# Attention inner loop regrouped by key block: four heads' weighted values and row sums accumulated per key, with the shared-expert filler work rescheduled to match

A Trainium2 kernel in raw Bass for eight cores, reviewed for correctness before it was run.

## The reference

~~~python
import numpy as np
import jax
import jax.numpy as jnp
def _softmax(x, axis=-1):
    return jax.nn.softmax(x, axis=axis)
def _gelu(x):
    return jax.nn.gelu(x, approximate=True)
def _silu(x):
    return jax.nn.silu(x)
def _sigmoid(x):
    return jax.nn.sigmoid(x)
def _layernorm(x, axis=-1, eps=1e-5):
    m = jnp.mean(x, axis=axis, keepdims=True)
    v = jnp.var(x, axis=axis, keepdims=True)
    return (x - m) / jnp.sqrt(v + eps)
def _scatter_add(tgt, idx, src, axis=0):
    return tgt.at[idx].add(src)
def _segment_sum(src, seg, n):
    return jax.ops.segment_sum(src, seg, n)
kernel_name = 'mk_prb_d1_jaxref_1024_f3efc2'
def setup_inputs(seed: int = 0):
    np.random.seed(seed)
    _w = jnp.asarray
    def _L0_attn_setup():
        import jax, jax.numpy as jnp
        import numpy as np
        NUM_HEADS = 16
        DIM = 1024
        HARMONICS = 32
        B, L = (2, 2048)
        def holo_linear(x, basis, phase, amp):
            resonance = jnp.einsum('bli,hi->blh', x, basis)
            w = amp * jnp.cos(phase)
            return jnp.einsum('blh,oh->blo', resonance, w)
        key = jax.random.key(seed)
        ks = jax.random.split(key, 13)
        two_pi = 2.0 * np.pi
        def make_proj(k0, k1):
            basis = jax.random.normal(k0, (HARMONICS, DIM), dtype=jnp.float32)
            basis = basis / jnp.linalg.norm(basis, axis=1, keepdims=True)
            phase = jax.random.normal(k1, (DIM, HARMONICS), dtype=jnp.float32) * two_pi
            amp = jnp.ones((DIM, HARMONICS), dtype=jnp.float32) / HARMONICS
            return (basis, phase, amp)
        x = jax.random.normal(ks[0], (B, L, DIM), dtype=jnp.float32)
        bq, pq, aq = make_proj(ks[1], ks[2])
        bk, pk, ak = make_proj(ks[3], ks[4])
        bv, pv, av = make_proj(ks[5], ks[6])
        bo, po, ao = make_proj(ks[7], ks[8])
        return {'x': x, 'basis_q': bq, 'phase_q': pq, 'amp_q': aq, 'basis_k': bk, 'phase_k': pk, 'amp_k': ak, 'basis_v': bv, 'phase_v': pv, 'amp_v': av, 'basis_o': bo, 'phase_o': po, 'amp_o': ao}
    _L0_attn_in = _L0_attn_setup()
    def _L0_ffn_setup():
        import jax, jax.numpy as jnp
        import numpy as np
        B, S, D = (1, 2048, 1024)
        E, K, F = (8, 2, 1408)
        NS = 2
        SCALE = 2.5
        def _swiglu_mlp(x, wg, wu, wd):
            return jax.nn.silu(x @ wg) * (x @ wu) @ wd
        key = jax.random.key(seed)
        ks = jax.random.split(key, 8)
        s = 0.02
        return {'hidden_states': jax.random.normal(ks[0], (B, S, D), jnp.float32), 'gate_w': jax.random.normal(ks[1], (E, D), jnp.float32) * s, 'w_gate': jax.random.normal(ks[2], (E, D, F), jnp.float32) * s, 'w_up': jax.random.normal(ks[3], (E, D, F), jnp.float32) * s, 'w_down': jax.random.normal(ks[4], (E, F, D), jnp.float32) * s, 'sw_gate': jax.random.normal(ks[5], (D, F * NS), jnp.float32) * s, 'sw_up': jax.random.normal(ks[6], (D, F * NS), jnp.float32) * s, 'sw_down': jax.random.normal(ks[7], (F * NS, D), jnp.float32) * s}
    _L0_ffn_in = _L0_ffn_setup()
    _d = {
        "L0_attn_x": _L0_attn_in["x"],
        "L0_attn_basis_q": _L0_attn_in["basis_q"],
        "L0_attn_phase_q": _L0_attn_in["phase_q"],
        "L0_attn_amp_q": _L0_attn_in["amp_q"],
        "L0_attn_basis_k": _L0_attn_in["basis_k"],
        "L0_attn_phase_k": _L0_attn_in["phase_k"],
        "L0_attn_amp_k": _L0_attn_in["amp_k"],
        "L0_attn_basis_v": _L0_attn_in["basis_v"],
        "L0_attn_phase_v": _L0_attn_in["phase_v"],
        "L0_attn_amp_v": _L0_attn_in["amp_v"],
        "L0_attn_basis_o": _L0_attn_in["basis_o"],
        "L0_attn_phase_o": _L0_attn_in["phase_o"],
        "L0_attn_amp_o": _L0_attn_in["amp_o"],
        "L0_ffn_gate_w": _L0_ffn_in["gate_w"],
        "L0_ffn_w_gate": _L0_ffn_in["w_gate"],
        "L0_ffn_w_up": _L0_ffn_in["w_up"],
        "L0_ffn_w_down": _L0_ffn_in["w_down"],
        "L0_ffn_sw_gate": _L0_ffn_in["sw_gate"],
        "L0_ffn_sw_up": _L0_ffn_in["sw_up"],
        "L0_ffn_sw_down": _L0_ffn_in["sw_down"],
    }
    _x0 = _d["L0_attn_x"]
    _d["L0_attn_x"] = jax.random.normal(jax.random.fold_in(jax.random.key(seed), 1), (8, 2048, 1024), dtype=_x0.dtype)
    del _x0
    return _d
def reference(L0_attn_x, L0_attn_basis_q, L0_attn_phase_q, L0_attn_amp_q, L0_attn_basis_k, L0_attn_phase_k, L0_attn_amp_k, L0_attn_basis_v, L0_attn_phase_v, L0_attn_amp_v, L0_attn_basis_o, L0_attn_phase_o, L0_attn_amp_o, L0_ffn_gate_w, L0_ffn_w_gate, L0_ffn_w_up, L0_ffn_w_down, L0_ffn_sw_gate, L0_ffn_sw_up, L0_ffn_sw_down):
    def _L0_attn_ref(x, basis_q, phase_q, amp_q, basis_k, phase_k, amp_k, basis_v, phase_v, amp_v, basis_o, phase_o, amp_o):
        import jax, jax.numpy as jnp
        import numpy as np
        NUM_HEADS = 16
        DIM = 1024
        HARMONICS = 32
        B, L = (2, 2048)
        def holo_linear(x, basis, phase, amp):
            resonance = jnp.einsum('bli,hi->blh', x, basis)
            w = amp * jnp.cos(phase)
            return jnp.einsum('blh,oh->blo', resonance, w)
        Bsz, Ls, C = x.shape
        head_dim = C // NUM_HEADS
        scale = head_dim ** (-0.5)
        def split_heads(t):
            return t.reshape(Bsz, Ls, NUM_HEADS, head_dim).transpose(0, 2, 1, 3)
        q = split_heads(holo_linear(x, basis_q, phase_q, amp_q))
        k = split_heads(holo_linear(x, basis_k, phase_k, amp_k))
        v = split_heads(holo_linear(x, basis_v, phase_v, amp_v))
        attn = jnp.einsum('bhqd,bhkd->bhqk', q, k) * scale
        attn = jax.nn.softmax(attn, axis=-1)
        out = jnp.einsum('bhqk,bhkd->bhqd', attn, v)
        out = out.transpose(0, 2, 1, 3).reshape(Bsz, Ls, C)
        return holo_linear(out, basis_o, phase_o, amp_o)
    def _L0_ffn_ref(hidden_states, gate_w, w_gate, w_up, w_down, sw_gate, sw_up, sw_down):
        import jax, jax.numpy as jnp
        import numpy as np
        B, S, D = (1, 2048, 1024)
        E, K, F = (8, 2, 1408)
        NS = 2
        SCALE = 2.5
        def _swiglu_mlp(x, wg, wu, wd):
            return jax.nn.silu(x @ wg) * (x @ wu) @ wd
        identity = hidden_states
        x = hidden_states.reshape(-1, hidden_states.shape[-1])
        T = x.shape[0]
        logits = x.astype(jnp.float32) @ gate_w.astype(jnp.float32).T
        scores = jax.nn.softmax(logits, axis=-1)
        topk_w, topk_i = jax.lax.top_k(scores, K)
        topk_w = topk_w / (topk_w.sum(-1, keepdims=True) + 1e-20) * SCALE
        combine = jnp.zeros((T, E), jnp.float32).at[jnp.arange(T)[:, None], topk_i].set(topk_w)
        g = jax.nn.silu(jnp.einsum('td,edf->etf', x, w_gate)) * jnp.einsum('td,edf->etf', x, w_up)
        expert_out = jnp.einsum('etf,efd->etd', g, w_down)
        y = jnp.einsum('te,etd->td', combine, expert_out).astype(x.dtype)
        y = y.reshape(identity.shape)
        return y + _swiglu_mlp(identity, sw_gate, sw_up, sw_down)
    x = L0_attn_x
    xn = _layernorm(x, axis=-1)
    x = x + _L0_attn_ref(xn, L0_attn_basis_q, L0_attn_phase_q, L0_attn_amp_q, L0_attn_basis_k, L0_attn_phase_k, L0_attn_amp_k, L0_attn_basis_v, L0_attn_phase_v, L0_attn_amp_v, L0_attn_basis_o, L0_attn_phase_o, L0_attn_amp_o) + _L0_ffn_ref(xn, L0_ffn_gate_w, L0_ffn_w_gate, L0_ffn_w_up, L0_ffn_w_down, L0_ffn_sw_gate, L0_ffn_sw_up, L0_ffn_sw_down)
    return x
~~~

## The kernel before

This version passed the check below.

Parts that the change does not touch are left out, as marked.

~~~python
import numpy as np
from contextlib import ExitStack
import concourse.bass as bass
import concourse.mybir as mybir
from concourse.bass_utils import run_bass_kernel_spmd
F32 = mybir.dt.float32
BF16 = mybir.dt.bfloat16
I32 = mybir.dt.int32
AF = mybir.ActivationFunctionType
ALU = mybir.AluOpType
AX = mybir.AxisListType.X
T = 2048
D = 1024
NC8 = 8
NT = 16
NTG = 4
NHEAD = 16
HARM = 32
E = 8
NFM = 11
NMOE = E * NFM
NFS = 22
NHID = NMOE + NFS
GSZ = 4
BIG = 100.0
EPS_LN = 1e-5
TWO_PI = 6.283185307179586
HALF_PI = 1.5707963267948966
INV_2PI = 1.0 / TWO_PI
PI_LO = 3.1415925
FBLK = ((0, 512), (512, 512), (1024, 384))
MT = NT
NEAR = 5
WPIECES = ((0, 1), (2, 3), (4,), (5,))
NG = NHEAD // 4
STEPS = [(qb, g, kc, pr) for qb in range(NTG) for g in range(NG)
         for kc in range(NT) for pr in range(2)]
NSTEP = len(STEPS)
NUNIT = NFS * NTG
FILL0, FILL1 = 2, 500
RK_UNIT = 4
WDA = 8
def blocks_done(s):
    return max(0, min(4 * NUNIT, (s + 1 - FILL0) * 4 * NUNIT // (FILL1 - FILL0)))
def step_of(q):
    return min(s for s in range(NSTEP) if blocks_done(s) > q)
def units_at(s, part):
    return [q // 4 for q in range(blocks_done(s - 1), blocks_done(s)) if q % 4 == part]
C_BQ, C_BK, C_BV, C_BO, C_GW, C_PH, C_AM, NPAR = 0, 256, 512, 768, 1024, 1088, 2112, 3136
SEM_NAMES = (
    "g_iota", "d_par", "v_self", "v_const", "v_cwred", "a_sin", "v_params", "v_w",
    "t_m", "v_m", "dx0", "dx1", "dx2", "dx3", "v_bn", "a_sd", "v_nb", "a_xn", "v_xnh", "g_xnl",
    "dxn0", "dxn1",
    "t_th", "t_tl", "a_fm", "a_xl", "t_g8", "v_lg", "t_k", "v_k", "t_rq", "a_rq",
    "t_qp", "a_qp", "v_cm", "t_cm", "v_mval", "t_bb", "v_bias",
    "v_sub", "a_exps", "v_comb", "v_mask", "t_rk", "v_rk", "v_addr", "v_nt", "d_ls", "d_list", "v_idx",
    "t_st", "a_exp", "t_pv", "v_pv", "v_rn", "t_ro", "a_ro",
    "dws0", "dws1", "dwd", "t_xg", "a_th", "v_h", "t_xu", "v_gl",
    "dxa", "dxb", "t_dn", "v_o", "doa", "dob",
    "t_g", "t_u", "t_gt", "t_x0", "t_x1", "t_y", "a_si", "a_x0", "a_x1", "a_y",
    "v_g", "v_gt", "v_y", "d_g00", "d_g01", "d_g1", "d_g2", "g_scd",
    "dwg0", "dwg1", "dwu0", "dwu1", "dwd0", "dwd1",
) + tuple(f"d_gr{b}_{e}" for b in range(2) for e in range(8)) + tuple(f"d_sc_{e}" for e in range(8))
def build_nc():
    nc = bass.Bass("TRN2", target_bir_lowering=False)
    x_h = nc.dram_tensor("x", [T, D], F32, kind="ExternalInput")
    par_h = nc.dram_tensor("par", [128, NPAR], F32, kind="ExternalInput")
    w_gate_h = nc.dram_tensor("w_gate", [E, D, 1408], F32, kind="ExternalInput")
    w_up_h = nc.dram_tensor("w_up", [E, D, 1408], F32, kind="ExternalInput")
    w_down_h = nc.dram_tensor("w_down", [E, 1408, D], F32, kind="ExternalInput")
    sw_gate_h = nc.dram_tensor("sw_gate", [D, 2816], F32, kind="ExternalInput")
    sw_up_h = nc.dram_tensor("sw_up", [D, 2816], F32, kind="ExternalInput")
    sw_down_h = nc.dram_tensor("sw_down", [2816, D], F32, kind="ExternalInput")
    out_h = nc.dram_tensor("out", [T, D], F32, kind="ExternalOutput")
    xn_d = nc.dram_tensor("xn_d", [T, D], BF16, kind="Internal")
    list_d = nc.dram_tensor("list_d", [128 * 128, 2], F32, kind="Internal")
    def sb(name, shape, dtype, stack, side=None):
        if side is None:
            return stack.enter_context(nc.sbuf_tensor(name, shape, dtype))
        return stack.enter_context(nc.sbuf_tensor(name, shape, dtype, side=side))
    def pt(name, shape, dtype, stack):
        return stack.enter_context(nc.psum_tensor(name, shape, dtype))
# ... lines 83 to 88 left out
    triu = sb("triu", [128, 128], BF16, so)
    ones_sq = sb("ones_sq", [128, 128], BF16, so)
    slot_addr = sb("slot_addr", [128, 128], I32, so)
    slot_ent = sb("slot_ent", [128, 256], F32, so)
# ... lines 93 to 99 left out
    w_am = sb("w_am", [32, 512], BF16, st1)
    basq = sb("basq", [128, NC8 * HARM], BF16, st1)
    bask4 = sb("bask4", [128, NC8 * 128], BF16, st1)
    baso4 = sb("baso4", [128, NC8 * 128], BF16, st1)
# ... lines 104 to 119 left out
    nbias = [sb(f"nbias{b}", [128, 1], F32, st1) for b in range(2)]
    resq = [sb(f"resq{b}", [HARM, 512], BF16, st1) for b in range(2)]
    colmax = sb("colmax", [128, 20], F32, st1)
    cm2 = sb("cm2", [128, 2], F32, st1)
# ... lines 124 to 166 left out
    st_a = ExitStack()
    qp = sb("qp", [128, NG * T], BF16, st_a)
    resk4 = sb("resk4", [128, T], BF16, st_a)
    resv = sb("resv", [128, NT * HARM], BF16, st_a)
    gt4 = sb("gt4", [128, NG * 128], BF16, st_a)
    p_sb = [sb(f"p_sb{b}", [128, 1024], BF16, st_a) for b in range(4)]
    r_sb = sb("r_sb", [128, 512], F32, st_a)
    z_sb = sb("z_sb", [128, 512], F32, st_a)
    rz = sb("rz", [128, 512], F32, st_a)
    th = [sb(f"th{b}", [128, 512], F32, st_a) for b in range(2)]
    hg = [sb(f"hg{b}", [128, 512], F32, st_a) for b in range(2)]
    st2p = ExitStack()
    p_s = [pt(f"p_s{b}", [128, 1024], F32, st2p) for b in range(2)]
    p_pv = [pt(f"p_pv{b}", [128, 512], F32, st2p) for b in range(2)]
    p_f = [pt(f"p_f{b}", [128, 512], F32, st2p) for b in range(2)]
    st2p.close()
# ... lines 183 to 223 left out
    def expert_tiles(eng, e, count, tile, rest):
# ... lines 225 to 237 left out
        def far_tiles():
# ... lines 239 to 250 left out
            for n in range(NEAR + 1, MT):
                nc.switch_bb(at(f"r{n}"))
                rest(n)
                eng.br(at("join"))
        return far_tiles
    def far_tail(eng, far):
        done = f"{eng.engine.name}_end"
# ... lines 258 to 261 left out
    def tile_counts(eng):
        regs = [eng.alloc_register(f"nt{e}_{eng.engine.name}") for e in range(E)]
        for e in range(E):
            eng.reg_load(regs[e], ntile[0:1, e:e + 1])
        return regs
    def slot_col(th, e, t, w=1):
        return th[:, (e * MT + t) * w:(e * MT + t + 1) * w]
    def weight_piece(e, j):
        b = e % 2
        if j < 4:
            dst, src = (weg[b], w_gate_h) if j < 2 else (weu[b], w_up_h)
            c0 = (j % 2) * 4
            return (dst.ap()[:, c0 * 1408:(c0 + 4) * 1408].rearrange("p (c f) -> p c f", c=4),
                    src[e, c0 * 128:(c0 + 4) * 128, :].rearrange("(c p) f -> p c f", p=128))
        f0, f1 = (0, 6) if j == 4 else (6, NFM)
        return (wed[b].ap()[:, f0 * D:f1 * D].rearrange("p (c f) -> p c f", c=f1 - f0),
                w_down_h[e, f0 * 128:f1 * 128, :].rearrange("(c p) f -> p c f", p=128))
    def wd_chunk(f):
        return (wd_a, f * D) if f < WDA else (wd_b, (f - WDA) * D)
    def tensor_program(te, S):
        def head_matrices():
            te.wait_ge(S["v_w"], 1)
            te.wait_ge(S["v_k"], 1)
            for half in range(2):
                if half == 1:
                    te.wait_ge(S["t_m"], 1)
                r0 = 64 * half
                for h in range(half, NHEAD, 2):
                    c = h // 2
                    te.matmul(p_q[0][0:32, h * 32:(h + 1) * 32],
                              w_bf[r0:r0 + 64, c * 32:(c + 1) * 32],
                              w_bf[r0:r0 + 64, 256 + c * 32:256 + (c + 1) * 32],
                              start=True, stop=True)
                for h in range(half, NHEAD, 2):
                    c, q = h // 2, 32 * (h % 4)
                    mm = te.matmul(p_q[1][q:q + 32, (h // 4) * 128:(h // 4 + 1) * 128],
                                   w_bf[r0:r0 + 64, 512 + c * 32:512 + (c + 1) * 32],
                                   baso4[r0:r0 + 64, c * 128:(c + 1) * 128],
                                   start=True, stop=True)
                mm.then_inc(S["t_m"], 1)
        def logits_and_v(i):
            te.wait_ge(S["a_fm"], i + 1)
            te.wait_ge(S["a_xl"], i + 1)
            if i >= 2:
                te.wait_ge(S["v_lg"], i - 1)
            elif i == 0:
                te.wait_ge(S["v_params"], 1)
            for c in range(NC8):
# ... lines 310 to 322 left out
        def project_q(tg):
# ... lines 324 to 327 left out
            for c in range(NC8):
                mm = te.matmul(p_q[1][0:HARM, :], basq[:, c * HARM:(c + 1) * HARM],
                               fm(xnh_fm, c, tg), start=(c == 0), stop=(c == NC8 - 1))
            mm.then_inc(S["t_rq"], 1)
            te.wait_ge(S["a_rq"], tg + 1)
            te.wait_ge(S["v_k"], tg + 1)
            for g in range(NG):
                if g >= 2:
                    te.wait_ge(S["a_qp"], 4 * tg + g - 1)
                te.matmul(p_q[g % 2][:, :], w_am[:, g * 128:(g + 1) * 128], resq[tg % 2][:, :],
                          start=True, stop=True).then_inc(S["t_qp"], 1)
        for i in range(NT):
            b = i % 2
            te.wait_ge(S["v_xnh"], i + 1)
# ... lines 342 to 346 left out
            mm.then_inc(S["t_th"], 1)
            te.wait_ge(S["g_xnl"], i + 1)
            if i >= 2:
                te.wait_ge(S["a_xl"], i - 1)
            for c in range(NC8):
                mm = te.transpose(p_tl[b][:, c * 128:(c + 1) * 128],
                                  xnl_tm[b][:, c * 128:(c + 1) * 128], ident_bf[:])
            mm.then_inc(S["t_tl"], 1)
            if i >= 1:
                logits_and_v(i - 1)
            if i >= 4 and i % 4 == 0:
                project_k(i // 4 - 1)
            if i == 6:
                head_matrices()
            if i >= 7 and i % 4 == 3:
                project_q((i - 7) // 4)
        logits_and_v(NT - 1)
        project_k(NTG - 1)
        project_q(NTG - 1)
        te.wait_ge(S["v_cm"], 1)
        te.wait_ge(S["v_lg"], NT)
        for k in range(2):
            mm = te.transpose(p_g8[0][0:1, k * 128:(k + 1) * 128], cm2[:, k:k + 1], ident_f[:])
        mm.then_inc(S["t_cm"], 1)
        te.wait_ge(S["v_mval"], 1)
        te.matmul(p_g8[0][:, 256:257], onesrow[:], mval[:],
                  start=True, stop=True).then_inc(S["t_bb"], 1)
        te.wait_ge(S["v_bias"], 1)
        te.wait_ge(S["a_qp"], NG * NTG)
        def scores(s):
            qb, g, kc, pr = STEPS[s]
            if s >= 2:
                te.wait_ge(S["a_exp"], s - 1)
            for j in range(2):
                r0 = 32 * (2 * pr + j)
                mm = te.matmul(p_s[pr][:, j * 512:(j + 1) * 512],
                               resk4[r0:r0 + 32, kc * 128:(kc + 1) * 128],
                               qp[r0:r0 + 32, g * T + qb * 512:g * T + qb * 512 + 512],
                               start=True, stop=True)
            mm.then_inc(S["t_st"], 1)
        def weighted_values(s):
            qb, g, kc, pr = STEPS[s]
            te.wait_ge(S["a_exp"], s + 1)
            if kc == 0 and s >= 32:
                te.wait_ge(S["v_pv"], 4 * (s // 32 - 1) + 2 * pr + 2)
            for j in range(2):
                q = 64 * pr + 32 * j
                te.matmul(p_pv[pr][q:q + 32, :], resv[:, kc * HARM:(kc + 1) * HARM],
                          p_sb[s % 4][:, j * 512:(j + 1) * 512],
                          start=(kc == 0), stop=(kc == NT - 1))
            for j in range(2):
                q = 64 - 64 * pr + 32 * j
                mm = te.matmul(p_pv[pr][q:q + 32, :], ones_sq[:, 0:32],
                               p_sb[s % 4][:, j * 512:(j + 1) * 512],
                               start=(kc == 0), stop=(kc == NT - 1))
            mm.then_inc(S["t_pv"], 1)
        def gate_up_block(q):
            m, part = q // 4, q % 4
            f, tg = m // NTG, m % NTG
            b, f0 = (f // 2) % 2, (f % 2) * 128
            if part == 0:
                if m % 8 == 0:
                    te.wait_ge(S[f"dws{b}"], 32 * (f // 4 + 1))
                if m >= 1:
                    te.wait_ge(S["v_h"], m)
                if m == RK_UNIT:
                    te.wait_ge(S["v_mask"], 1)
                    te.matmul(p_f[0][:, 0:128], triu[:], msk[:], start=True, stop=False)
                    te.matmul(p_f[0][:, 0:128], ones_sq[:], cum2[:, 0:128],
                              start=False, stop=True)
                    te.matmul(p_f[0][:, 128:136], ones_sq[:], cum2[:, 128:136],
                              start=True, stop=True).then_inc(S["t_rk"], 1)
                    te.wait_ge(S["v_rk"], 1)
            elif part == 2 and m >= 1:
                te.wait_ge(S["v_gl"], m)
            ws = ws_g if part < 2 else ws_u
            for c in range(4 * (part % 2), 4 * (part % 2) + 4):
                mm = te.matmul(p_f[part // 2][:, :],
                               ws[b][:, c * 256 + f0:c * 256 + f0 + 128], fm(xnh_fm, c, tg),
                               start=(c == 0), stop=(c == NC8 - 1))
            if part == 1:
                mm.then_inc(S["t_xg"], 1)
            elif part == 3:
                mm.then_inc(S["t_xu"], 1)
        for s in range(NSTEP + 2):
            if s < NSTEP:
                scores(s)
            if s >= 2:
                weighted_values(s - 2)
            for q in range(blocks_done(s - 1), blocks_done(s)):
                gate_up_block(q)
        for tg in range(NTG):
            if tg == 0:
                te.wait_ge(S["v_pv"], 4 * NTG * NG)
            else:
                te.wait_ge(S["a_ro"], tg)
            te.wait_ge(S["v_rn"], NG * (tg + 1))
            for g in range(NG):
                mm = te.matmul(p_pv[0][:, :], gt4[:, g * 128:(g + 1) * 128],
                               qp[:, g * T + tg * 512:g * T + tg * 512 + 512],
                               start=(g == 0), stop=(g == NG - 1))
            mm.then_inc(S["t_ro"], 1)
        te.wait_ge(S["dwd"], 16)
        for i in range(NT):
            if i >= 2:
                te.wait_ge(S["v_o"], i - 1)
            for f in range(NFS):
                if i == 0 and f == WDA:
                    te.wait_ge(S["dwd"], 48)
                wd, off = wd_chunk(f)
                for half in range(2):
                    te.matmul(p_o[i % 2][:, half * 512:half * 512 + 512],
                              g_all[:, (i * NFS + f) * 128:(i * NFS + f + 1) * 128],
                              wd[:, off + half * 512:off + half * 512 + 512],
                              start=(f == 0), stop=False)
            if i % 4 == 0:
                te.wait_ge(S["a_ro"], i // 4 + 1)
            for half in range(2):
                mm = te.matmul(p_o[i % 2][:, half * 512:half * 512 + 512],
                               reso4[:, i * 128:(i + 1) * 128],
                               w_bd[:, half * 512:half * 512 + 512], start=False, stop=True)
            mm.then_inc(S["t_dn"], 1)
        counts = tile_counts(te)
        te.wait_ge(S["v_o"], NT)
        def x_transposes(bank, src, done):
            for c in range(NC8):
                mm = te.transpose(bank[:, c * 128:(c + 1) * 128], src[:, c * 128:(c + 1) * 128],
                                  ident_bf[:])
            mm.then_inc(done, 1)
# ... lines 476 to 478 left out
        for e in range(E):
            b = e % 2
            k0 = e * MT
            def tile(t, e=e, k0=k0, b=b):
# ... lines 483 to 490 left out
                def gate_up(blk):
                    n = 3 * k + blk
                    f0, fn = FBLK[blk]
                    if n >= 2:
                        te.wait_ge(S["a_si"], max(n - 1, 3 * k0))
                    for c in range(NC8):
                        mm = te.matmul(p_g[n % 2][:, 0:fn], xT[:, c * 128:(c + 1) * 128],
# ... lines 498 to 500 left out
                    if n >= 2:
                        te.wait_ge(S["v_g"], max(n - 1, 3 * k0))
                    if t == 0 and blk == 0:
                        te.wait_ge(S[f"dwu{b}"], 32 * (e // 2 + 1))
                    for c in range(NC8):
# ... lines 506 to 508 left out
                    mm.then_inc(S["t_u"], 1)
                def g_transposes(blk, bank):
                    te.wait_ge(S["v_g"], 3 * k + blk + 1)
                    f0, fn = FBLK[blk]
                    for q in range(fn // 128):
                        mm = te.transpose(bank[:, q * 128:(q + 1) * 128],
                                          g_tm[k % 2][:, f0 + q * 128:f0 + (q + 1) * 128],
                                          ident_bf[:])
# ... lines 517 to 529 left out
                if t >= 1:
                    te.wait_ge(S["a_x0"], min(e + 2, E))
                g_transposes(0, p_gt)
                gate_up(2)
# ... lines 534 to 553 left out
                te.wait_ge(S["v_gt"], 3 * k + 3)
                if t == 0 and e + 1 < E:
                    te.wait_ge(S[f"d_g0{(e + 1) % 2}"], 16 * ((e + 1) // 2 + 1))
                    x_transposes(p_gt, xg0[(e + 1) % 2], S["t_x0"])
# ... lines 558 to 569 left out
    def vector_program(v, S):
# ... lines 571 to 580 left out
        v.tensor_single_scalar(triu[:], iota2d[:], 0.0, ALU.is_gt)
        v.memset(ones_sq[:], 1.0).then_inc(S["v_const"], 1)
        def stats(i):
            b = i % 2
# ... lines 585 to 598 left out
        P = par[:, C_PH:C_PH + 1024]
# ... lines 600 to 614 left out
        def cos_clamp():
# ... lines 616 to 620 left out
            v.tensor_scalar(cw_t[:], cw_t[:], PI_LO, -PI_LO, ALU.min,
                            ALU.max).then_inc(S["v_cwred"], 1)
        def cos_weights():
            v.wait_ge(S["a_sin"], 1)
# ... lines 625 to 698 left out
        logits_out(NT - 2)
        logits_out(NT - 1)
        query_max(NTG - 2)
        keys_out(NTG - 1)
        query_max(NTG - 1)
        v.wait_ge(S["v_self"], own)
        chain(v.tensor_reduce(cm2[:, 0:1], colmax[:, 0:16], AX, ALU.max))
        v.tensor_reduce(cm2[:, 1:2], colmax[:, 16:20], AX, ALU.max).then_inc(S["v_cm"], 1)
        v.wait_ge(S["t_cm"], 1)
        chain(v.tensor_reduce(mrow[:, 0:2], p_g8[0][0:1, 0:256].rearrange("p (k t) -> p k t", k=2),
                              AX, ALU.max))
        v.wait_ge(S["v_self"], own)
        v.tensor_tensor(mval[:], mrow[:, 0:1], mrow[:, 1:2], ALU.mult).then_inc(S["v_mval"], 1)
# ... lines 712 to 719 left out
        def route_shift():
            v.wait_ge(S["v_lg"], NT)
            chain(v.tensor_reduce(m16[:], v3(lg_all), AX, ALU.max))
            v.wait_ge(S["v_self"], own)
            v.tensor_tensor(v3(s_all), v3(lg_all), b3(m16), ALU.subtract).then_inc(S["v_sub"], 1)
        def route_first():
# ... lines 726 to 731 left out
            v.wait_ge(S["v_self"], own)
            chain(v.tensor_reduce(m16[:], v3(s_all), AX, ALU.max))
            v.wait_ge(S["v_self"], own)
            chain(v.tensor_tensor(v3(eq_all), v3(s_all), b3(m16), ALU.is_equal))
# ... lines 736 to 739 left out
            v.wait_ge(S["v_self"], own)
            chain(v.tensor_reduce(a16[:], v3(tmp_all), AX, ALU.min))
            v.wait_ge(S["v_self"], own)
            chain(v.tensor_tensor(v3(mk1), v3(tmp_all), b3(a16), ALU.is_equal))
            v.wait_ge(S["v_self"], own)
        def route_second():
# ... lines 746 to 749 left out
            v.wait_ge(S["v_self"], own)
            chain(v.tensor_reduce(m2_16[:], v3(s_all), AX, ALU.max))
            v.wait_ge(S["v_self"], own)
            chain(v.tensor_tensor(v3(eq_all), v3(s_all), b3(m2_16), ALU.is_equal))
# ... lines 754 to 756 left out
            v.wait_ge(S["v_self"], own)
            chain(v.tensor_reduce(a16[:], v3(tmp_all), AX, ALU.min))
            v.wait_ge(S["v_self"], own)
            chain(v.tensor_tensor(v3(mk2), v3(tmp_all), b3(a16), ALU.is_equal))
# ... lines 761 to 801 left out
        def route_slots():
# ... lines 803 to 811 left out
            chain(v.tensor_tensor(rank[:], rank[:], spos[:], ALU.subtract))
            v.tensor_single_scalar(ntile[:], nrow_i[:], 1, ALU.max).then_inc(S["v_nt"], 1)
            v.wait_ge(S["v_self"], own)
            chain(v.tensor_tensor(rank[:], rank[:], msk[:], ALU.mult))
            v.wait_ge(S["v_self"], own)
            chain(v.tensor_tensor(spos_i[:], spos[:], rank[:], ALU.add))
            v.wait_ge(S["v_self"], own)
            chain(v.tensor_single_scalar(stile[:], spos_i[:], 7, ALU.arith_shift_right))
            chain(v.tensor_scalar(slot_addr[:], spos_i[:], 127, 7, ALU.bitwise_and,
                                  ALU.logical_shift_left))
            v.wait_ge(S["v_self"], own)
            chain(v.tensor_copy(rank[:], slot_addr[:]))
            chain(v.tensor_copy(spos[:], stile[:]))
            v.wait_ge(S["v_self"], own)
            chain(v.tensor_tensor(rank[:], rank[:], spos[:], ALU.add))
            v.wait_ge(S["v_self"], own)
            chain(v.tensor_tensor(slot_addr[:], rank[:], eoff[:], ALU.add))
            v.tensor_copy(slot_ent.ap().rearrange("p (i w) -> p i w", w=2)[:, :, 0],
                          tokid[:]).then_inc(S["v_addr"], 1)
        def swish(m):
            b = m % 2
            v.wait_ge(S["a_th"], m + 1)
            if m >= 2:
                v.wait_ge(S["v_gl"], m - 1)
            v.scalar_tensor_tensor(hg[b][:], th[b][:], 1.0, p_f[0][:, :], ALU.add,
                                   ALU.mult).then_inc(S["v_h"], 1)
        def swiglu(m):
            b, f, tg = m % 2, m // NTG, m % NTG
            v.wait_ge(S["t_xu"], m + 1)
            v.wait_ge(S["v_h"], m + 1)
            v.scalar_tensor_tensor(
                bass.AP(g_all, (4 * tg * NFS + f) * 128, [[NFS * T, 128], [NFS * 128, 4], [1, 128]]),
                hg[b].ap().rearrange("p (i t) -> p i t", i=4), 0.5,
                p_f[1].ap().rearrange("p (i t) -> p i t", i=4), ALU.mult,
                ALU.mult).then_inc(S["v_gl"], 1)
        def take_pair(n, pr):
            r0 = 64 * pr
            v.wait_ge(S["t_pv"], 32 * n + 31 + pr)
            if n >= 1:
                v.wait_ge(S["v_rn"], n)
            v.tensor_copy(r_sb[r0:r0 + 64, :], p_pv[pr][r0:r0 + 64, :]).then_inc(S["v_pv"], 1)
            v.tensor_copy(z_sb[r0:r0 + 64, :],
                          p_pv[pr][64 - r0:128 - r0, :]).then_inc(S["v_pv"], 1)
        def invert(n, part):
            v.wait_ge(S["v_pv"], 4 * n + 4)
            if n >= 1:
                v.wait_ge(S["v_rn"], n)
            chain(v.reciprocal(rz[:, part * 128:part * 128 + 128],
                               z_sb[:, part * 128:part * 128 + 128]))
        def normalise(n):
            qb, g = n // NG, n % NG
            v.wait_ge(S["v_self"], own)
            v.wait_ge(S["t_pv"], 32 * n + 32)
            v.tensor_tensor(qp[:, g * T + qb * 512:g * T + qb * 512 + 512], r_sb[:], rz[:],
                            ALU.mult).then_inc(S["v_rn"], 1)
        v.wait_ge(S["dxn0"], 128)
        v.wait_ge(S["dxn1"], 128)
        for s in range(NSTEP + 8):
            n, k = (s - 32) // 32, (s - 32) % 32
            if n >= 0:
                if k < 2:
                    take_pair(n, k)
                elif k < 6:
                    invert(n, k - 2)
                elif k == 6:
                    normalise(n)
            if s == 0:
                route_shift()
            elif s == 2:
                route_first()
            elif s == 6:
                route_second()
            elif s == 10:
                route_counts()
            elif s == 14:
                route_weights()
            if s < NSTEP:
                for m in units_at(s, 1):
                    swish(m)
                for m in units_at(s, 3):
                    swiglu(m)
            if s == step_of(4 * RK_UNIT):
                route_ranks()
            elif s == step_of(4 * RK_UNIT) + 4:
                route_slots()
        v.wait_ge(S["d_list"], 16)
        v.tensor_copy(tok_idx[:], list_sb.ap().rearrange("p (i w) -> p i w", w=2)[:, :, 0]
                      ).then_inc(S["v_idx"], 1)
        for i in range(NT):
            b = i % 2
            v.wait_ge(S["dxa"] if b == 0 else S["dxb"], 16 * (i // 2 + 1))
            if i >= 2:
                v.wait_ge(S["doa"] if b == 0 else S["dob"], 16 * (i // 2))
# ... lines 905 to 908 left out
        for e in range(E):
            k0 = e * MT
            def tile(t, e=e, k0=k0):
                k = k0 + t
                def glu(blk):
# ... lines 914 to 916 left out
                    v.wait_ge(S["a_si"], n + 1)
                    if blk == 0 and k >= 2:
                        v.wait_ge(S["t_gt"], max(3 * (k - 1), 3 * k0))
                    v.scalar_tensor_tensor(g_tm[k % 2][:, f0:f0 + fn], silu[n % 2][:, 0:fn],
                                           list_sb[:, 2 * k + 1:2 * k + 2],
                                           p_u[n % 2][:, 0:fn],
                                           ALU.mult, ALU.mult).then_inc(S["v_g"], 1)
                def g_copy(blk, bank):
                    f0, fn = FBLK[blk]
                    v.wait_ge(S["t_gt"], 3 * k + blk + 1)
                    if blk == 0 and k >= 2:
                        v.wait_ge(S["t_y"], max(2 * (k - 1), 2 * k0))
                    v.tensor_copy(gT[k % 2][:, f0:f0 + fn], bank[:, 0:fn]).then_inc(S["v_gt"], 1)
                glu(0)
                glu(1)
# ... lines 932 to 936 left out
                if t >= 2:
                    v.wait_ge(S[f"d_sc_{e}"], 16 * (t - 1))
                elif e >= 1:
                    v.wait_ge(S["g_scd"], e)
                v.tensor_copy(y_sb[k % 2][:, 512:1024], p_y[1][:, :]).then_inc(S["v_y"], 1)
# ... lines 942 to 949 left out
    def scalar_program(s, S):
# ... lines 951 to 963 left out
        def queries_out(tg):
            s.wait_ge(S["t_rq"], tg + 1)
            if tg >= 2:
                s.wait_ge(S["t_qp"], 4 * (tg - 1))
            s.activation(resq[tg % 2][:], p_q[1][0:HARM, :], AF.Copy).then_inc(S["a_rq"], 1)
            for g in range(NG):
                s.wait_ge(S["t_qp"], 4 * tg + g + 1)
                s.activation(qp[:, g * T + tg * 512:g * T + tg * 512 + 512], p_q[g % 2][:, :],
                             AF.Copy).then_inc(S["a_qp"], 1)
        def std_dev(i):
            s.wait_ge(S["v_bn"], i + 1)
            if i >= 2:
                s.wait_ge(S["v_nb"], i - 1)
            s.activation(std[i % 2][:], mv[i % 2][:, 1:2], AF.Sqrt,
                         bias=epsln[:]).then_inc(S["a_sd"], 1)
        std_dev(0)
        for i in range(NT):
            b = i % 2
            s.wait_ge(S["v_nb"], i + 1)
            if i >= 2:
                s.wait_ge(S["g_xnl"], i - 1)
            s.activation(xn_f[b][:], x_tm[i % 4][:], AF.Identity, scale=rstd[b][:],
                         bias=nbias[b][:]).then_inc(S["a_xn"], 1)
            if i + 1 < NT:
                std_dev(i + 1)
            if i >= 1:
                evict(i - 1)
            if i == 4:
                s.wait_ge(S["v_cwred"], 1)
                s.activation(cw_f[:], cw_t[:], AF.Sin, scale=-1.0).then_inc(S["a_sin"], 1)
            if i >= 8 and i % 4 == 0:
                queries_out((i - 8) // 4)
        evict(NT - 1)
        queries_out(NTG - 2)
        queries_out(NTG - 1)
        s.wait_ge(S["v_bias"], 1)
        for k in range(NSTEP):
            s.wait_ge(S["t_st"], k + 1)
            if k >= 4:
                s.wait_ge(S["t_pv"], k - 3)
            s.activation(p_sb[k % 4][:], p_s[k % 2][:, :], AF.Exp,
                         scale=0.125, bias=bias128[:]).then_inc(S["a_exp"], 1)
            if k == 1:
                s.wait_ge(S["v_sub"], 1)
                s.activation(s_all[:], s_all[:], AF.Exp).then_inc(S["a_exps"], 1)
            for m in units_at(k, 1):
                s.wait_ge(S["t_xg"], m + 1)
                if m >= 2:
                    s.wait_ge(S["v_h"], m - 1)
                s.activation(th[m % 2][:], p_f[0][:, :], AF.Tanh,
                             scale=0.5).then_inc(S["a_th"], 1)
        for tg in range(NTG):
            s.wait_ge(S["t_ro"], tg + 1)
            s.activation(reso4[:, tg * 512: tg * 512 + 512], p_pv[0][:, :],
                         AF.Copy).then_inc(S["a_ro"], 1)
        s.wait_ge(S["v_nt"], 1)
        counts = tile_counts(s)
        s.wait_ge(S["v_o"], NT)
        s.wait_ge(S["t_x0"], 1)
        s.activation(xgT0[0][:], p_gt[:, :], AF.Copy).then_inc(S["a_x0"], 1)
        far = []
        for e in range(E):
            k0 = e * MT
            def tile(t, e=e, k0=k0):
                k = k0 + t
                for blk, (f0, fn) in enumerate(FBLK):
                    n = 3 * k + blk
                    s.wait_ge(S["t_g"], n + 1)
                    if n >= 2:
                        s.wait_ge(S["v_g"], max(n - 1, 3 * k0))
                    s.activation(silu[n % 2][:, 0:fn], p_g[n % 2][:, 0:fn],
                                 AF.Silu).then_inc(S["a_si"], 1)
                if t + 1 < MT:
# ... lines 1037 to 1039 left out
                    s.activation(xgT1[(t + 1) % 2][:], p_xt[:, :], AF.Copy).then_inc(S["a_x1"], 1)
                if t == 0 and e + 1 < E:
                    s.wait_ge(S["t_x0"], e + 2)
                    s.activation(xgT0[(e + 1) % 2][:], p_gt[:, :], AF.Copy).then_inc(S["a_x0"], 1)
                s.wait_ge(S["t_y"], 2 * k + 1)
                if t >= 2:
                    s.wait_ge(S[f"d_sc_{e}"], 16 * (t - 1))
                elif e >= 1:
                    s.wait_ge(S["g_scd"], e)
                s.activation(y_sb[k % 2][:, 0:512], p_y[0][:, :], AF.Copy).then_inc(S["a_y"], 1)
# ... lines 1050 to 1058 left out
    def gpsimd_program(g, S):
# ... lines 1060 to 1077 left out
        def scatter_slots(j0, j1):
            for j in range(j0, j1):
                g.indirect_dma_start(list_d[:, :],
                                     bass.IndirectOffsetOnAxis(ap=slot_addr[:, j:j + 1], axis=0),
                                     slot_ent[:, 2 * j:2 * j + 2], None).then_inc(S["d_ls"], 16)
        for i in range(NT):
            b = i % 2
            g.wait_ge(S["v_xnh"], i + 1)
# ... lines 1086 to 1090 left out
            if i == 6:
                load_pair(0)
            elif i == 9:
                load_pair(1)
        g.wait_ge(S["v_addr"], 1)
# ... lines 1096 to 1098 left out
        for p in range(2, NFS // 2):
            g.wait_ge(S["t_xu"], 8 * (p - 1))
            load_pair(p)
            if p < 5:
                scatter_slots(32 * (p - 1), 32 * p)
        g.wait_ge(S["t_xu"], NUNIT)
        load_down(wd_b[:, 0:7 * D], WDA, WDA + 7)
        load_down(wd_b[:, 7 * D:14 * D], WDA + 7, NFS)
# ... lines 1107 to 1109 left out
        def gather(dst, e, t, done):
            g.indirect_dma_start(dst[:, :], None, xn_d[:, :],
                                 bass.IndirectOffsetOnAxis(ap=slot_col(tok_idx, e, t), axis=0)
                                 ).then_inc(S[done], 16)
        g.wait_ge(S["v_rn"], NTG * NG)
        g.wait_ge(S["t_ro"], NTG)
        for j in range(4):
            load_piece(0, j)
# ... lines 1118 to 1128 left out
        counts = tile_counts(g)
        g.wait_ge(S["v_o"], NT)
        g.wait_ge(S["doa"], 128)
        g.wait_ge(S["dob"], 128)
        far = []
        for e in range(E):
# ... lines 1135 to 1139 left out
            def tile(t, e=e, k0=k0, load_next=load_next):
                k = k0 + t
                if t == 0 and e + 2 < E:
                    g.wait_ge(S["t_x0"], e + 1)
                    gather(xg0[e % 2], e + 2, 0, f"d_g0{e % 2}")
                if t in (1, 2) and e + 1 < E:
                    g.wait_ge(S["t_x1"], 15 * e + t)
                    gather(xgn[t], e + 1, t, f"d_g{t}")
                if 1 <= t and t + 2 < MT:
                    g.wait_ge(S["t_x1"], 15 * e + (t if t >= 3 else 0))
                    gather(xgr[t % 2], e, t + 2, f"d_gr{t % 2}_{e}")
# ... lines 1151 to 1177 left out
    def sync_program(sy, S):
# ... lines 1179 to 1189 left out
        sy.dma_start(list_sb[:, :], list_d.ap().rearrange("(p r) w -> p (r w)", p=128)
                     ).then_inc(S["d_list"], 16)
        sy.wait_ge(S["t_xu"], NUNIT)
        for i in range(2):
            sy.dma_start(x4[i][:, :], x_h[i * 128:(i + 1) * 128, :]
                         ).then_inc(S["dxa"] if i == 0 else S["dxb"], 16)
        for i in range(NT):
# ... lines 1197 to 1201 left out
            sy.dma_start(out_h[i * 128:(i + 1) * 128, :], o4[b][:, :]
                         ).then_inc(S["doa"] if b == 0 else S["dob"], 16)
        sy.wait_ge(S["doa"], 16 * (NT // 2))
        sy.wait_ge(S["dob"], 16 * (NT // 2))
    with ExitStack() as st_sem:
        S = {nm: st_sem.enter_context(nc.semaphore(nm)) for nm in SEM_NAMES}
# ... lines 1208 to 1214 left out
_NC_CACHE = None
def kernel(**inputs):
    global _NC_CACHE
    if _NC_CACHE is None:
        _NC_CACHE = build_nc()
# ... lines 1220 to 1249 left out
~~~

## The change

The change merges the two head-pair steps of each key block when the weighted values are accumulated. One call now runs four value matmuls into `p_pv[0]` and four row-sum matmuls into `p_pv[1]`, so each group of heads leaves PSUM in two full 128-partition copies instead of four half copies. Scores and exponentials stay at pair granularity in 512 half-steps, while the gate/up filler blocks are issued once per key, on even half-steps. The counts on `t_pv` and `v_pv` are rescaled accordingly.

~~~diff
--- before.py
+++ after.py
@@ -32,17 +32,19 @@
 MT = NT
 NEAR = 5
 WPIECES = ((0, 1), (2, 3), (4,), (5,))
 NG = NHEAD // 4
-STEPS = [(qb, g, kc, pr) for qb in range(NTG) for g in range(NG)
-         for kc in range(NT) for pr in range(2)]
-NSTEP = len(STEPS)
+KEYS = [(qb, g, kc) for qb in range(NTG) for g in range(NG) for kc in range(NT)]
+NKEY = len(KEYS)
+NSTEP = 2 * NKEY
 NUNIT = NFS * NTG
-FILL0, FILL1 = 2, 500
+FILL0, FILL1 = 1, 250
 RK_UNIT = 4
 WDA = 8
 def blocks_done(s):
-    return max(0, min(4 * NUNIT, (s + 1 - FILL0) * 4 * NUNIT // (FILL1 - FILL0)))
+    def after(k):
+        return max(0, min(4 * NUNIT, (k + 1 - FILL0) * 4 * NUNIT // (FILL1 - FILL0)))
+    return after(s // 2)
 def step_of(q):
     return min(s for s in range(NSTEP) if blocks_done(s) > q)
 def units_at(s, part):
     return [q // 4 for q in range(blocks_done(s - 1), blocks_done(s)) if q % 4 == part]
@@ -373,9 +375,10 @@
                   start=True, stop=True).then_inc(S["t_bb"], 1)
         te.wait_ge(S["v_bias"], 1)
         te.wait_ge(S["a_qp"], NG * NTG)
         def scores(s):
-            qb, g, kc, pr = STEPS[s]
+            qb, g, kc = KEYS[s // 2]
+            pr = s % 2
             if s >= 2:
                 te.wait_ge(S["a_exp"], s - 1)
             for j in range(2):
                 r0 = 32 * (2 * pr + j)
@@ -383,23 +386,19 @@
                                resk4[r0:r0 + 32, kc * 128:(kc + 1) * 128],
                                qp[r0:r0 + 32, g * T + qb * 512:g * T + qb * 512 + 512],
                                start=True, stop=True)
             mm.then_inc(S["t_st"], 1)
-        def weighted_values(s):
-            qb, g, kc, pr = STEPS[s]
-            te.wait_ge(S["a_exp"], s + 1)
-            if kc == 0 and s >= 32:
-                te.wait_ge(S["v_pv"], 4 * (s // 32 - 1) + 2 * pr + 2)
-            for j in range(2):
-                q = 64 * pr + 32 * j
-                te.matmul(p_pv[pr][q:q + 32, :], resv[:, kc * HARM:(kc + 1) * HARM],
-                          p_sb[s % 4][:, j * 512:(j + 1) * 512],
-                          start=(kc == 0), stop=(kc == NT - 1))
-            for j in range(2):
-                q = 64 - 64 * pr + 32 * j
-                mm = te.matmul(p_pv[pr][q:q + 32, :], ones_sq[:, 0:32],
-                               p_sb[s % 4][:, j * 512:(j + 1) * 512],
-                               start=(kc == 0), stop=(kc == NT - 1))
+        def weighted_values(k):
+            kc = KEYS[k][2]
+            te.wait_ge(S["a_exp"], 2 * k + 2)
+            if kc == 0 and k >= NT:
+                te.wait_ge(S["v_pv"], 2 * (k // NT))
+            for bank, lhs in ((p_pv[0], resv[:, kc * HARM:(kc + 1) * HARM]),
+                              (p_pv[1], ones_sq[:, 0:32])):
+                for j in range(4):
+                    mm = te.matmul(bank[32 * j:32 * j + 32, :], lhs,
+                                   p_sb[(2 * k + j // 2) % 4][:, (j % 2) * 512:(j % 2) * 512 + 512],
+                                   start=(kc == 0), stop=(kc == NT - 1))
             mm.then_inc(S["t_pv"], 1)
         def gate_up_block(q):
             m, part = q // 4, q % 4
             f, tg = m // NTG, m % NTG
@@ -430,15 +429,15 @@
                 mm.then_inc(S["t_xu"], 1)
         for s in range(NSTEP + 2):
             if s < NSTEP:
                 scores(s)
-            if s >= 2:
-                weighted_values(s - 2)
+            if s % 2 == 1 and s >= 3:
+                weighted_values((s - 3) // 2)
             for q in range(blocks_done(s - 1), blocks_done(s)):
                 gate_up_block(q)
         for tg in range(NTG):
             if tg == 0:
-                te.wait_ge(S["v_pv"], 4 * NTG * NG)
+                te.wait_ge(S["v_pv"], 2 * NTG * NG)
             else:
                 te.wait_ge(S["a_ro"], tg)
             te.wait_ge(S["v_rn"], NG * (tg + 1))
             for g in range(NG):
@@ -843,36 +842,34 @@
                 bass.AP(g_all, (4 * tg * NFS + f) * 128, [[NFS * T, 128], [NFS * 128, 4], [1, 128]]),
                 hg[b].ap().rearrange("p (i t) -> p i t", i=4), 0.5,
                 p_f[1].ap().rearrange("p (i t) -> p i t", i=4), ALU.mult,
                 ALU.mult).then_inc(S["v_gl"], 1)
-        def take_pair(n, pr):
-            r0 = 64 * pr
-            v.wait_ge(S["t_pv"], 32 * n + 31 + pr)
+        def take_group(n):
+            v.wait_ge(S["t_pv"], NT * (n + 1))
             if n >= 1:
                 v.wait_ge(S["v_rn"], n)
-            v.tensor_copy(r_sb[r0:r0 + 64, :], p_pv[pr][r0:r0 + 64, :]).then_inc(S["v_pv"], 1)
-            v.tensor_copy(z_sb[r0:r0 + 64, :],
-                          p_pv[pr][64 - r0:128 - r0, :]).then_inc(S["v_pv"], 1)
+            v.tensor_copy(r_sb[:], p_pv[0][:, :]).then_inc(S["v_pv"], 1)
+            v.tensor_copy(z_sb[:], p_pv[1][:, :]).then_inc(S["v_pv"], 1)
         def invert(n, part):
-            v.wait_ge(S["v_pv"], 4 * n + 4)
+            v.wait_ge(S["v_pv"], 2 * n + 2)
             if n >= 1:
                 v.wait_ge(S["v_rn"], n)
             chain(v.reciprocal(rz[:, part * 128:part * 128 + 128],
                                z_sb[:, part * 128:part * 128 + 128]))
         def normalise(n):
             qb, g = n // NG, n % NG
             v.wait_ge(S["v_self"], own)
-            v.wait_ge(S["t_pv"], 32 * n + 32)
+            v.wait_ge(S["t_pv"], NT * (n + 1))
             v.tensor_tensor(qp[:, g * T + qb * 512:g * T + qb * 512 + 512], r_sb[:], rz[:],
                             ALU.mult).then_inc(S["v_rn"], 1)
         v.wait_ge(S["dxn0"], 128)
         v.wait_ge(S["dxn1"], 128)
         for s in range(NSTEP + 8):
             n, k = (s - 32) // 32, (s - 32) % 32
             if n >= 0:
-                if k < 2:
-                    take_pair(n, k)
-                elif k < 6:
+                if k == 1:
+                    take_group(n)
+                elif 2 <= k < 6:
                     invert(n, k - 2)
                 elif k == 6:
                     normalise(n)
             if s == 0:
@@ -999,9 +996,9 @@
         s.wait_ge(S["v_bias"], 1)
         for k in range(NSTEP):
             s.wait_ge(S["t_st"], k + 1)
             if k >= 4:
-                s.wait_ge(S["t_pv"], k - 3)
+                s.wait_ge(S["t_pv"], k // 2 - 1)
             s.activation(p_sb[k % 4][:], p_s[k % 2][:, :], AF.Exp,
                          scale=0.125, bias=bias128[:]).then_inc(S["a_exp"], 1)
             if k == 1:
                 s.wait_ge(S["v_sub"], 1)
~~~

## The check

The check is the build for the chip, then a run in the instruction-level simulator with its race detector on. The run must end, and the outputs must be finite and agree with the reference within bounds. The ways it can end:

A. it passes
B. a data race: two accesses to the same memory (SBUF, PSUM or DRAM) that nothing orders, a PSUM bank conflict among them
C. a semaphore race: a wait that different increments can meet, or an increment or clear that is not ordered with a wait and can change what the wait sees
D. deadlock or hang: instructions wait on each other for ever, whether the build finds the cycle, the simulator stops, or the run times out
E. NaN or inf turns up in an output or on the way
F. wrong values: finite, but they differ from the reference by more than the check allows
G. a read of memory that was never written or still holds another tile's data, or an access out of bounds
H. the build refuses the kernel: no space, an operand or instruction that the hardware rules do not allow, or a check of the builder such as low-precision accumulation
I. the chip stops the program with an error

## The review, before the run

**Accumulators.** `weighted_values(k)` reads `p_sb[(2 * k + j // 2) % 4]`, which are the tiles written by exponentials 2k and 2k+1. Head j goes to partitions 32j. On `kc == 0` each `start` touches one quadrant of one bank. The Trainium skill (PSUM — Partial Sum Buffer) says the written bits are cleared per bank and quadrant, so the four groups in a bank do not disturb one another. Safe.

**p_sb reuse.** Exponential k waits `t_pv >= k // 2 - 1`. For k=4 and 5 that is 1, and for k=6 and 7 it is 2, which is exactly the call that read the slot. The tensor loop reaches those calls at s=3 and s=5, before the scores that follow. Safe.

**p_s.** `scores(s)` still waits `a_exp >= s - 1`. Safe.

**Loop ends.** s=3 gives key 0 and s=513 gives key 255, so `t_pv` ends at 256. `v_pv` ends at 32, which matches `2 * NTG * NG`.

**take_group(n).** It runs at vector step 32n+33 and waits `t_pv >= 16(n+1)`, produced at tensor step 32n+33. The next `kc == 0` call is at step 32n+35 and waits `v_pv >= 2(n+1)`. `r_sb`, `z_sb` and `rz` are protected by `v_rn` and `v_self`. `normalise` overwrites `qp` only after the scores that read it. Safe, and the last one (step 518) fits in `NSTEP + 8`.

**Filler schedule.** This deserves the least trust. `after(k)` is now k·352//249, so an even step can issue two blocks. Previously (s−1)·352//498 gave at most one per step. Ordinary units tolerate this: `v_h` and `v_gl` waits look back three blocks, which always lie in an earlier step.

The ranking unit is different. Block 16 is part 0 of unit `RK_UNIT` = 4.
- `after(12)` = 4224//249 = 16 and `after(13)` = 4576//249 = 18. Step 26 therefore issues blocks 16 and 17, and `step_of(16)` is 26.
- Tensor, step 26: block 16 issues the rank matmuls into `p_f[0]`, increments `t_rk`, then stops at `te.wait_ge(S["v_rk"], 1)`. Block 17 (part 1), which raises `t_xg` to 5, comes after that wait.
- Scalar, step 26: exponential 26 can run, then `units_at(26, 1)` is [4], so it stops at `s.wait_ge(S["t_xg"], m + 1)`, needing 5 while the count is 4.
- Vector, step 26: the same `units_at(26, 1)` runs `swish(4)` first, which stops at `v.wait_ge(S["a_th"], m + 1)`, needing 5. `route_ranks()` stands below it, under `if s == step_of(4 * RK_UNIT):`.

The body of `route_ranks` is not shown. However, `v_rk` releases `p_f[0]` after `t_rk`, so its increment must follow the rank matmuls. An earlier route call could not supply it: the vector engine would wait for block 16 before the `swish(3)` that block 16 itself needs through `v_h >= 4`.

The cycle is tensor → `v_rk` → vector → `a_th` → scalar → `t_xg` → tensor. Each engine's program is in order, so none can step past its wait.

In the old schedule step 26 held only block 16 (24·352//498 = 16, 25·352//498 = 17). Block 17 came at step 27, so `route_ranks()` preceded `swish(4)`. Grouping two blocks into one step removed that order. Calling `route_ranks()` before the step's `swish`, or keeping block 17 out of that step, would restore it.

**Earlier failures.** Nothing before step 26 looks racy, the new operands have legal shapes and quadrant starts, and no new tile is read unwritten.

Chances: A 3%, B 2%, C 1%, D 91%, E 0.5%, F 1%, G 0.5%, H 0.5%, I 0.5%.

Forecast: D.

## The result

The version deadlocked.

~~~text
DeadlockException: Deadlock detected!
simulate(): machine quiescent with 5 timeline(s) still parked — deadlock:
  core 0 I-1074: parked on SemWait { wait: SyncWait { sync_type: semaphore, id: 144, ant_name: Some("v_rk"), wait_mode: sem_ge_imm, wait_value: Some(1), wait_reg: None }, receive_overhead_ns: 12 }
  core 0 I-22331: parked on SemWait { wait: SyncWait { sync_type: semaphore, id: 161, ant_name: Some("a_th"), wait_mode: sem_ge_imm, wait_value: Some(5), wait_reg: None }, receive_overhead_ns: 11 }
  core 0 I-26834: parked on SemWait { wait: SyncWait { sync_type: semaphore, id: 160, ant_name: Some("t_xg"), wait_mode: sem_ge_imm, wait_value: Some(5), wait_reg: None }, receive_overhead_ns: 4 }
  core 0 I-31267: parked on SemWait { wait: SyncWait { sync_type: semaphore, id: 145, ant_name: Some("v_addr"), wait_mode: sem_ge_imm, wait_value: Some(1), wait_reg: None }, receive_overhead_ns: 8 }
  core 0 I-33566: parked on SemWait { wait: SyncWait { sync_type: semaphore, id: 147, ant_name: Some("d_ls"), wait_mode: sem_ge_imm, wait_value: Some(2048), wait_reg: None }, receive_overhead_ns: 0 }
  Core 0: PE waits for DVE, DVE waits for ACT, ACT waits for PE.
  The program has branches, so an instruction said to be still to come may never run.
  Core 0: PE is stuck at I-1074 (EventSemaphore, just before kernel.py:423): v_rk (Sem144) is 0 and must be >= 1. DVE I-22336 (TensorCopy, kernel.py:799) would add 1, but comes 5 instructions after I-22331, where DVE is stuck.
  Core 0: DVE is stuck at I-22331 (EventSemaphore, just before kernel.py:835): a_th (Sem161) is 4 and must be >= 5. ACT I-26836 (Activation, kernel.py:1010) would add 1, but comes 2 instructions after I-26834, where ACT is stuck; 83 more instructions would add to it.
  Core 0: ACT is stuck at I-26834 (EventSemaphore, just before kernel.py:1010): t_xg (Sem160) is 4 and must be >= 5. PE I-1082 (Matmult, kernel.py:423) would add 1, but comes 8 instructions after I-1074, where PE is stuck; 83 more instructions would add to it.
  Core 0: SP is stuck at I-33566 (EventSemaphore, just before kernel.py:1187): d_ls (Sem147) is 0 and must be >= 2048. PL I-31271 (DMACopy, kernel.py:1077) would add 16, but comes 4 instructions after I-31267, where PL is stuck; 127 more instructions would add to it.
  Core 0: PL is stuck at I-31267 (EventSemaphore, just before kernel.py:1072): v_addr (Sem145) is 0 and must be >= 1. DVE I-22365 (TensorCopy, kernel.py:828) would add 1, but comes 34 instructions after I-22331, where DVE is stuck.
~~~

## The repair

A later version passed the same check. Against the failing version:

~~~diff
--- before.py
+++ after.py
@@ -876,26 +876,26 @@
                 route_shift()
             elif s == 2:
                 route_first()
             elif s == 6:
                 route_second()
             elif s == 10:
                 route_counts()
             elif s == 14:
                 route_weights()
+            if s == step_of(4 * RK_UNIT):
+                route_ranks()
             if s < NSTEP:
                 for m in units_at(s, 1):
                     swish(m)
                 for m in units_at(s, 3):
                     swiglu(m)
-            if s == step_of(4 * RK_UNIT):
-                route_ranks()
-            elif s == step_of(4 * RK_UNIT) + 4:
+            if s == step_of(4 * RK_UNIT) + 4:
                 route_slots()
         v.wait_ge(S["d_list"], 16)
         v.tensor_copy(tok_idx[:], list_sb.ap().rearrange("p (i w) -> p i w", w=2)[:, :, 0]
                       ).then_inc(S["v_idx"], 1)
         for i in range(NT):
             b = i % 2
             v.wait_ge(S["dxa"] if b == 0 else S["dxb"], 16 * (i // 2 + 1))
             if i >= 2:
                 v.wait_ge(S["doa"] if b == 0 else S["dob"], 16 * (i // 2))
~~~

## Which parts matter

Each of these was run through the same check:

- only the part of the repair at lines 885 to 885 (from `if s < NSTEP:`) of the failing version: failed with a data race ("PsumBankConflict: PSUM bank conflict (core 0): PE WRITE(p_f0) and the earlier DVE READ(p_f0) both use PSUM bank 6, partitions 0-31, and nothing orders them: the earlier instruction is DVE instruction #238 and engine PE is only synchronized with DVE instructions through #236. Two engines may not access one 2048-byte PSUM bank within the same 32-partition quadrant at the same time, reads included and whether or not their bytes overlap (here partitions 0-127 on DVE and 0-127 on PE): the bank is one single-ported RAM per partition and the hardware does not a")
- only the part of the repair at lines 890 to 892 (from `if s == step_of(4 * RK_UNIT):`) of the failing version: deadlocked, as before

## Why

The fault is a call order in the vector program that the denser filler schedule made illegal. The new `blocks_done` computes `after(s // 2)`, which is k·352//249 at key k.

`after(12)` is 16 and `after(13)` is 18, so step 26 issues blocks 16 and 17 together. Block 16 is part 0 of unit `RK_UNIT` = 4, which holds the ranking matmuls. Block 17 is part 1 of the same unit, which raises `t_xg`. The old formula gave 16 before step 26, 17 after it and 18 after step 27, so the two blocks lay in separate steps.

In code order at step 26:

- The tensor engine raises `t_rk`, then stands at `te.wait_ge(S["v_rk"], 1)`. The increment of `t_xg` to 5 follows, at the end of block 17. The tool places it eight instructions later, which fits the four matmuls of part 0 and the four of part 1.
- The scalar engine stands at `s.wait_ge(S["t_xg"], m + 1)` with m = 4. The Tanh that raises `a_th` to 5 follows.
- The vector engine runs `swish(m)` for the units of the step first and stands at `v.wait_ge(S["a_th"], m + 1)`. The `route_ranks()` call stands below it.

The tensor engine therefore waits for the vector engine, the vector engine for the scalar engine, and the scalar engine for the tensor engine. The message agrees: `v_rk` is 0, `a_th` is 4 and `t_xg` is 4. The TensorCopy that would raise `v_rk` comes five instructions after the wait at which the vector engine is stuck.

The other two parked engines are victims. GpSimd waits for `v_addr`, whose increment comes 34 instructions after the stuck vector wait. The sync engine waits for `d_ls`, which GpSimd's slot scatters raise.

The repair puts `route_ranks()` above the `swish` loop of the step. The vector engine then raises `v_rk` before it waits on `a_th`, so the cycle cannot form. This removes the cause and does not merely silence the check.

The runs of parts show that the insertion and the deletion are both needed. With only the insertion, the deadlock did not appear, but `route_ranks()` was called twice in that step. That version failed with a PSUM bank conflict between a tensor write to `p_f0` and an earlier vector read of it.

The likely account is that the second call reads `p_f[0]` after `swish(4)`. Unit 5 waits only for `v_h` before it writes that bank, so nothing orders that read before the write. The body of `route_ranks` is left out and the message gives no line for the read, so this account is an inference.

With only the deletion, `route_ranks()` is never called. Nothing then supplies `v_rk`, and that version deadlocked too.

Changing `elif` to `if` for `route_slots()` belongs to the deletion. Left as `elif`, it would attach to `if s < NSTEP:`, and step 30 would never reach it (not run).

The rewritten `weighted_values`, `take_group`, `invert` and `normalise`, with their new `t_pv` and `v_pv` counts, have nothing to do with the fault. The repair leaves them alone and the version passes.

## On a chip

The fault would hang a chip as well: the waits form a cycle in three in-order programs, and no timing can satisfy it. The Trainium skill (Debugging Trainium Hangs) names an unsatisfiable set of semaphore waits as a kernel-level cause of hangs, and an execute that outlives its limit comes back as `NRT_TIMEOUT` or status 1204. No chip run is shown.

## The review in hindsight

The forecast was right in letter, cause and place. The deciding step was to put numbers into the new formula at the one special unit, "Step 26 therefore issues blocks 16 and 17", and then to read the three programs in order within that step.

The inference that `v_rk` is raised only inside `route_ranks()`, below `swish(4)`, was made without the function's body. The tool message bears it out, with the TensorCopy five instructions past the stuck wait.

The first cure it offered, calling `route_ranks()` before the step's `swish`, is the one in the repair. It did not say that the old call must go, and the run with both calls in place failed with a PSUM bank conflict. The second cure, keeping block 17 out of that step, was not run.

## What to carry to other kernels

When a change lets one schedule step hold more work items than before, recompute the schedule at every item with a special handshake. Then walk each engine's program order within that step, because an order that held across two steps can be lost when they merge. When moving a call that supplies a semaphore, move it whole: in the runs here, adding the early call without removing the late one raced, and removing the late one without adding the early one still deadlocked.
